# A change to a kernel

A Trainium2 kernel in raw Bass. Each change is traced through the code before it is run; then its result is given, and at the end why.

## The inputs

From the reference program:

~~~python
kernel_name = 'mk_cond_seq_d2_seqx_r4_4bc551'
~~~

The reference program's inputs, by name, type and shape:

~~~text
x: float32 [2, 1024, 288]
cond_1152: float32 [2, 288]
L0_cond_W_qkv: float32 [288, 864]
L0_cond_b_qkv: float32 [864]
L0_cond_W_proj: float32 [288, 288]
L0_cond_b_proj: float32 [288]
L0_cond_W_fc1: float32 [288, 1152]
L0_cond_b_fc1: float32 [1152]
L0_cond_W_fc2: float32 [1152, 288]
L0_cond_b_fc2: float32 [288]
L0_cond_W_ada: float32 [288, 1728]
L0_cond_b_ada: float32 [1728]
L1_cond_qkv_w: float32 [288, 864]
L1_cond_qkv_b: float32 [864]
L1_cond_proj_w: float32 [288, 288]
L1_cond_proj_b: float32 [288]
L1_cond_fc1_w: float32 [288, 1152]
L1_cond_fc1_b: float32 [1152]
L1_cond_fc2_w: float32 [1152, 288]
L1_cond_fc2_b: float32 [288]
L1_cond_ada_w: float32 [288, 1728]
L1_cond_ada_b: float32 [1728]
~~~

## The kernel

This version passes the check below. Parts that the changes do not touch are left out, as marked.

~~~python
from contextlib import ExitStack
import concourse.bass as bass
from concourse import mybir
F32 = mybir.dt.float32
F16 = mybir.dt.float16
BF16 = mybir.dt.bfloat16
ALU = mybir.AluOpType
ACT = mybir.ActivationFunctionType
AX = mybir.AxisListType
P = 128
B, L, C = 2, 1024, 288
H, D = 16, 18
FF = 4 * C
NT = B * L // P
TB = L // P
KB = 2
R = C - KB * P
EPS = 1e-6
HS, WS = 16.0, 64.0
UN = 1.0 / (HS * WS)
HG = 4
MROWS = 3 * HG
NPAIR = B * H // 2
BPAIR = H // 2
HROWS = 64
SW = 32
# ... lines 27 to 29 left out
BPARTS = -(-2 * H // PG)
NPART = 2 * BPARTS
KR = 3 * D
MR = 2
# ... lines 34 to 36 left out
RING = 5
# ... lines 38 to 40 left out
VW = 32
NW_QKV, NW_FC1, NW_FC2 = 3 * C, FF, C
def hidden_blocks_kernel(nc, x, cond, qkv_w, qkv_b, proj_w, proj_b, fc1_w, fc1_b, fc2_w, fc2_b,
                         ada_w, ada_b, identity, ones_rows, lo_rows, max_rows, zeros, out):
    gelus = [ACT.Gelu_apprx_tanh, ACT.Gelu]
    with ExitStack() as ctx:
        def sb(name, shape, dt=F32):
            return ctx.enter_context(nc.sbuf_tensor(name, shape, dt))
        def sem(name):
            return ctx.enter_context(nc.semaphore(name))
        x_sb = sb("x_sb", [P, NT, C])
        tokens = sb("tokens", [P, 10240])
        mlp_area = sb("mlp_area", [P, 16384], BF16)
        stack_area = sb("stack_area", [P, RING * 2 * L], F16)
        v_sb = sb("v_sb", [P, NT, H, D])
# ... lines 56 to 58 left out
        w_proj_area = sb("w_proj", [P, 5 * C], F16)
        w_proj = w_proj_area[:].rearrange("p (k n) -> p k n", k=5)
# ... lines 61 to 64 left out
        ada = sb("ada", [P, B, 6, C])
        fc2_bias = sb("fc2_bias", [P, C])
        ident = sb("ident", [P, P])
        ident16 = sb("ident16", [P, P], F16)
        ones_raw = sb("ones_raw", [P, R])
        ones_blk = sb("ones_blk", [P, R], F16)
        lo_row = sb("lo_row", [P, 1])
        power = sb("power", [P, 1])
        eps_pair = sb("eps_pair", [P, 2])
        bn = sb("bn", [P, 2, 6])
        mv = sb("mv", [P, 2, 2])
        mean_var = sb("mean_var", [P, NT, 2])
        rstd = sb("rstd", [P, NT])
        carrier = sb("carrier", [P, 1])
# ... lines 79 to 92 left out
        tail = tokens[:, (5 * B * L + 5 * 2 * C) // 2:]
# ... lines 94 to 105 left out
        hs = [free[:, 4 * C + C * i:5 * C + C * i].bitcast(F16).rearrange("p (s n) -> p s n", s=2)
              for i in range(2)]
        hT = [free[:, 6 * C + 320 * i:6 * C + 320 * (i + 1)].bitcast(F16).rearrange("p (k n) -> p k n", k=5)
              for i in range(2)]
        y_sb = free[:, 3520:3520 + 2 * C].rearrange("p (a n) -> p a n", a=2)
        free2 = mlp_area[:]
        h2T = free2[:, 9216:11776].bitcast(F16).rearrange("p (k n) -> p k n", k=5)
        gs = free2[:, 0:2 * FT * 512].bitcast(F16).rearrange("p (f s n) -> p f s n", f=FT, s=2)
        mlp_hs = [free2[:, 13824 + 2 * C * i:13824 + 2 * C * (i + 1)].bitcast(F16).rearrange("p (s n) -> p s n", s=2)
                  for i in range(4)]
        g_sb = [free2[:, 11776 + 1024 * i:11776 + 1024 * (i + 1)].bitcast(F32) for i in range(2)]
        free_v = v_sb[:].rearrange("p t h d -> p (t h d)")
        ada_cols = free_v[:, 2048:2048 + 2 * C].rearrange("p (r n) -> p r n", r=2)
        free3 = [mlp_area[:].bitcast(F32), tokens[:]]
# ... lines 120 to 125 stand in the diff
        def bank(i):
            return ps[:, i, :]
        HALF = 3 * C // 2
        def bank16(i, dt):
            return ps[:, i, :].bitcast(dt)
# ... lines 131 to 149 left out
        FIRST_BANKS = (4, 5, 6, 7)
        MLP_BANKS = (0, 1, 6, 7)
        HC, NPIECE, NSTEP, MT, KBUF = 32, 4, 16, 7, 3
# ... lines 153 to 169 left out
        proj_low = [w_proj_area[:, 2 * C:4 * C], free_v[:, 4224:4224 + C].bitcast(F16)]
# ... lines 171 to 193 left out
        msa_in = [sem(f"msa_in{b}") for b in range(B)]
        late_in, gate_in = sem("late_in"), sem("gate_in")
        stat_raw, stat_agg, stat_ready, rstd_ready = (sem("stat_raw"), sem("stat_agg"), sem("stat_ready"),
                                                      sem("rstd_ready"))
        xn_done = [sem(f"xn_done{i}") for i in range(3)]
        h_ready = [sem(f"h_ready{i}") for i in range(3)]
        hi_ready = [sem(f"hi_ready{i}") for i in range(3)]
        lo_ready = [sem(f"lo_ready{i}") for i in range(3)]
        turned = [sem(f"turned{i}") for i in range(3)]
        hT_ready = [sem(f"hT_ready{i}") for i in range(3)]
        qkv_mm, qk_ready, v_ready = sem("qkv_mm"), sem("qk_ready"), sem("v_ready")
# ... lines 205 to 209 left out
        max_mm, max_done, neg_done, split_done = (sem("max_mm"), sem("max_done"), sem("neg_done"),
                                                  sem("split_done"))
        parts_ready, max_turned, max_row = sem("parts_ready"), sem("max_turned"), sem("max_row")
# ... lines 213 to 218 stand in the diff
        out_done = sem("out_done")
        CONSTS = 16 * 3
        FULL, MIXED = 1, 6
        def head_rows_job(w, b, i):
            src = []
            for a in range(4):
                first, end = HC * a, HC * (a + 1)
                src.append((slice(first, first + D), w.rearrange("(r a d) n -> a d r n", r=4, a=4)[a][:, 2 * i:2 * i + 2]))
                pad = first + D
# ... lines 228 to 281 left out
        def row_orders(m):
            first, end = 126 * m, min(126 * (m + 1), 3 * C)
# ... lines 284 to 298 left out
        def loaded(l, i):
            if (l, i) in ACT_JOBS[0:QKV_JOBS]:
                return w_first[i], 16 * len(JOBS[l][i][0])
            jobs = (JOBS[0] + JOBS[1])[QKV_JOBS:NJ * l + i + 1]
# ... lines 303 to 308 stand in the diff
        EARLY_BANKS, SIDE_BANKS = (0, 1, 7, 2, 3, 4, 5, 6), (0, 1, 7)
        SCORES_FIRST = -1
        def part_rows(n):
            return min(PROWS, 2 * C - PROWS * (n % BPARTS))
        def part_place(p, x, j):
            u, g = divmod(2 * (2 * (p % BPAIR) + j) + x, PG)
            return BPARTS * (p // BPAIR) + u, D * g
        def parts_used(p):
            return sorted({part_place(p, x, j)[0] for x in range(2) for j in range(2)})
        FIRST_PAIR = [min(p for p in range(NPAIR) if n in parts_used(p)) for n in range(NPART)]
        PAIRS_OF = [[p for p in range(NPAIR) if n in parts_used(p)] for n in range(NPART)]
# ... lines 320 to 337 left out
        def plan_banks():
# ... lines 339 to 341 left out
            at = {b: ALL_SLOTS[0] for b in EARLY_BANKS}
# ... lines 343 to 353 left out
        def freed(step):
# ... lines 355 to 360 left out
            if step[0] == "O":
                return o_ready, step[1] + 1
            if step[0] == "T":
                return hT_ready[0], step[1] + 1
            if step[0] == "V":
                return v_ready, step[1] + 1
            return ada_sum, 2
        def stack_copy(p, x, j, i):
            n, first = part_place(p, x, j)
            low = i == (2 if x else 1)
            to = HROWS * j + D * i
# ... lines 372 to 379 stand in the diff
            return cols[:, :, half, :, e, :]
        def heads_of(dst, x):
            return dst.rearrange("p (h x d) -> p x h d", x=2, d=D)[:, x]
        def columns_of(src, x):
            return src[:, C * x:C * (x + 1)].rearrange("p (h d) -> p h d", d=D)
        block = ctx.enter_context(nc.Block())
        @block.sync
        def _(sp):
# ... lines 388 to 393 left out
            def store_ada(l, r):
                sp.wait_ge(ada_sum, 2 * l + r + 1)
                for g, place in enumerate(ADA_PLACES[r]):
                    sp.dma_start(ada_rows[l, :, place, :], ada_cols[SW * g:SW * g + B, r, :]).then_inc(ada_stored, 16)
                sp.wait_ge(ada_stored, 16 * (6 * l + (6 if r else 2)))
            def spread_ada(l, b, first, end, done):
                sp.dma_start(*spread_of(l, b, first, end)).then_inc(done, 16)
# ... lines 401 to 414 left out
            def load_tokens(q):
                sp.dma_start(x_sb[:, 4 * q:4 * q + 4, :], x_v[:, 4 * q:4 * q + 4, :]).then_inc(x_in[q], 16)
# ... lines 417 to 454 left out
            for b in range(B):
                spread_ada(0, b, 2, 6, late_in)
            store_maxima(0)
            for p in range(NPAIR):
                if p + 2 < NPAIR:
# ... lines 460 to 462 left out
                if p + 1 < NPAIR:
                    store_maxima(p + 1)
            sp.wait_ge(part_mm, QC * NPART)
# ... lines 466 to 472 stand in the diff
            for r in range(2):
                store_ada(1, r)
            sp.wait_ge(h_ready[0], NT)
            sp.wait_ge(proj_y, NT)
            for b in range(B):
                spread_ada(1, b, 0, 3, msa_in[b])
            sp.wait_ge(h_ready[2], NT)
            for b in range(B):
# ... lines 481 to 485 left out
            def fetch_q(i):
# ... lines 487 to 489 left out
                for a in range(4):
                    sp.dma_start(q_rows[i % 2][HC * a:HC * a + D], src[a]).then_inc(q_in[i % 2], 16)
# ... lines 492 to 499 left out
            def fetch_v(i):
# ... lines 501 to 503 left out
                for g in range(4):
                    sp.dma_start(v_rows[HC * g:HC * g + D], src[g]).then_inc(v_in, 16)
# ... lines 506 to 545 left out
        def _(pool):
# ... lines 547 to 563 left out
            def finish_weights(i):
                src = raw(0, i)
                pool.wait_ge(w_scaled, 4 * (i + 1) if i < KB else 4 * KB + 3)
# ... lines 567 to 578 left out
            def invert(t, n):
                pool.wait_ge(stat_ready, n + 1)
                nc.gpsimd.tensor_tensor(rstd[:, bass.ds(t, 1)], mean_var[:, t, 1:2],
                                        power[:], ALU.pow).then_inc(rstd_ready, 1)
            def split_part(n):
# ... lines 584 to 587 left out
                for c in range(QC):
                    cols = slice(512 * c, 512 * (c + 1))
                    pool.wait_ge(part_taken, QC * n + c + 1)
                    nc.gpsimd.tensor_copy(part_hi[n % 2][rows, cols], part_f[rows, cols]).then_inc(part_high, 1)
                    pool.wait_ge(part_high, QC * n + c + 1)
# ... lines 593 to 598 stand in the diff
                parts = max_parts[:].rearrange("p t (j q) -> p q t j", q=MR)
                pool.wait_ge(neg_done, p + 1)
                nc.gpsimd.tensor_scalar(scaled, neg, 1.0 / ONE_ROW, None, ALU.mult).then_inc(split_done, 1)
                if p:
                    pool.wait_ge(max_turned, p)
                pool.wait_ge(split_done, 2 * p + 1)
                nc.gpsimd.tensor_copy(parts[:, 0], scaled).then_inc(split_done, 1)
                pool.wait_ge(split_done, 2 * p + 2)
# ... lines 607 to 614 stand in the diff
                    pool.wait_ge(cell_wide, 2 * k)
                nc.gpsimd.tensor_tensor(cell_scale, cell_inv, pair_mask[:].unsqueeze(1).to_broadcast([P, CELLS, 2]),
                                        ALU.mult).then_inc(scale_ready, 1)
                pool.wait_ge(scale_ready, k + 1)
                e = split_cells(cells[k % 2])
                nc.gpsimd.tensor_tensor(e, e, cell_scale.unsqueeze(2).to_broadcast([P, CELLS, H, 2]), ALU.mult
# ... lines 621 to 633 left out
            def first_rstd(b):
                tiles = slice(TB * b, TB * (b + 1))
                pool.wait_ge(stat_ready, TB * (b + 1))
                nc.gpsimd.tensor_tensor(rstd[:, tiles].unsqueeze(2), mean_var[:, tiles, 1:2],
                                        power[:].unsqueeze(1).to_broadcast([P, TB, 1]), ALU.pow).then_inc(rstd_ready, TB)
# ... lines 639 to 641 left out
            nc.gpsimd.memset(flat[:, :, D + 1:VW], 0.0).then_inc(v_padded, 1)
# ... lines 643 to 646 left out
            for l in range(2):
                if l == 0:
# ... lines 649 to 651 left out
                    pool.wait_ge(ada_mm, 2)
                    for p in range(NPAIR):
                        if p + 2 in FIRST_PAIR:
# ... lines 655 to 669 stand in the diff
                            pool.wait_ge(x_mid, NT + t + 1)
                        for t in OUT_AT.get(k - 2, ()):
                            pool.wait_ge(rstd_ready, 3 * NT + t + 1)
# ... lines 673 to 678 left out
                        for t in OUT_AT.get(k, ()):
                            add_projection(1, t)
                        for t in OUT_AT.get(k - 1, ()):
                            invert(t, 3 * NT + t)
# ... lines 683 to 688 left out
                def add_mlp(t):
                    n = NT * l + t
                    pool.wait_ge(fc2_y, n + 1)
                    nc.gpsimd.tensor_tensor(y_sb[:, t % 2, :], y_sb[:, t % 2, :], ada[:, t // TB, 5, :],
                                            ALU.mult).then_inc(fc2_g, 1)
                    pool.wait_ge(fc2_g, n + 1)
                    nc.gpsimd.tensor_tensor(x_sb[:, t, :], x_sb[:, t, :], y_sb[:, t % 2, :],
                                            ALU.add).then_inc(x_new, 1)
                if l:
                    pool.wait_ge(gate_in, 16 * B)
                add_mlp(0)
                if l == 0:
# ... lines 701 to 704 left out
                    nc.gpsimd.memset(tokens[:, 0:8192], 0.0).then_inc(zeros_set, 1)
# ... lines 706 to 715 left out
        def _(dve):
# ... lines 717 to 728 left out
            def statistics(t, n):
                nc.vector.bn_stats(bn[:, 0, :], x_sb[:, t, :]).then_inc(stat_raw, 1)
                dve.wait_ge(stat_raw, n + 1)
                nc.vector.memset(carrier[:], 0.0)
                nc.vector.bn_aggr(mv[:, 0, :], bn[:, 0, :]).then_inc(stat_agg, 1)
                dve.wait_ge(stat_agg, n + 1)
                nc.vector.tensor_tensor(mean_var[:, t, :], mv[:, 0, :], eps_pair[:], ALU.add
                                        ).then_inc(stat_ready, 1)
            def normalise(ph, t, u, n, k, b, s):
                nc.vector.scalar_tensor_tensor(xn[u], x_sb[:, t, :], mean_var[:, t, 0:1], ada[:, b, s + 1, :],
                                               ALU.subtract, ALU.mult).then_inc(xn_done[ph], 1)
                dve.wait_ge(rstd_ready, k + 1)
                dve.wait_ge(xn_done[ph], n + 1)
                nc.vector.scalar_tensor_tensor(hn[u], xn[u], rstd[:, bass.ds(t, 1)], ada[:, b, s, :],
                                               ALU.mult, ALU.add).then_inc(h_ready[ph], 1)
            def low_part(ph, i, n, parts=None):
                both = parts or parts_of(ph, i)
                dve.wait_ge(hi_ready[ph], n + 1)
                nc.vector.tensor_tensor(both[:, 1, :], hn[i % 2], both[:, 0, :], ALU.subtract
                                        ).then_inc(lo_ready[ph], 1)
            def ada_round(l, r, bk):
# ... lines 750 to 756 left out
                nc.vector.scalar_tensor_tensor(cols, bank(bk)[rows, 0:C], ada_factor[rows, r:r + 1], cols,
                                               ALU.mult, ALU.add).then_inc(ada_sum, 1)
            def reduce_scores(p, t, half, j, bk):
# ... lines 760 to 762 left out
                nc.vector.reduce_max(row_max[:, p % 2, t, j, half:half + 1], bank(bk), AX.X).then_inc(max_done, 1)
# ... lines 764 to 769 left out
            def normalise_o(p, bk):
                o = bank(bk).rearrange("p (t j d) -> p t j d", j=2, d=VW)
                recip = o_recip[:].rearrange("p (t j) -> p t j", j=2)
                dve.wait_ge(o_turned, p + 1)
                if p == 0:
# ... lines 775 to 782 stand in the diff
            def split_weights(l, i):
                src, n, dst_hi, dst_lo, (done, count) = JOBS[l][i]
                dve.wait_ge(*loaded(l, i))
                if l:
                    dve.wait_ge(done, count)
                nc.vector.tensor_scalar(dst_hi, raw(l, i), WS, None, ALU.mult).then_inc(w_high, 1)
                jobs_done["high"] += 1
                dve.wait_ge(w_high, jobs_done["high"])
                if dst_lo is None:
                    nc.vector.tensor_scalar(w_mask[:, 0:n], dst_hi, lo_row[:, 0:1], None, ALU.mult
# ... lines 793 to 798 left out
            def low_weights(i):
# ... lines 800 to 807 left out
                nc.vector.scalar_tensor_tensor(dst_lo, raw(1, i), WS, dst_hi, ALU.mult, ALU.subtract
                                               ).then_inc(w_ready, 1)
            def attention():
                for s in ALL_SLOTS:
# ... lines 812 to 815 left out
                    for step in other_of(s):
                        if step[0] == "A":
                            ada_round(0, 1, BANK_OF[step])
# ... lines 819 to 824 stand in the diff
                if not peeled:
# ... lines 826 to 859 stand in the diff
                dve.wait_ge(x_new, t + 1)
                statistics(t, 2 * NT + t)
            def mlp_chunk(l, c, last):
                for f in range(FT):
                    n = FT * (4 * l + c) + f
                    if l == 0 and f in (1, 3) and (not isinstance(c, int) or c):
                        new_statistics(4 * c - 2 + f // 2)
                    if not last and f % 2 == 0:
                        i = f // 2
                        if i:
                            low_part(2, i - 1, NT * l + 4 * (c + 1) + i - 1)
                        if i < 4:
                            mlp_normalise(l, 4 * (c + 1) + i, i)
# ... lines 873 to 884 left out
                    nc.vector.scalar_tensor_tensor(gs[:, f, 1, :], g_sb[f % 2], HS, gs[:, f, 0, :],
                                                   ALU.mult, ALU.subtract).then_inc(g_split, 1)
# ... lines 887 to 891 left out
                for i in range(6 if last else 4):
                    if i < 4:
# ... lines 894 to 897 left out
                        nc.vector.scalar_tensor_tensor(y_sb[:, i % 2, :], bank(4 + i % 2)[:, 0:C], UN,
                                                       fc2_bias[:], ALU.mult, ALU.add).then_inc(fc2_y, 1)
# ... lines 900 to 974 left out
            def close_statistics(b):
                dve.wait_ge(stat_raw, TB * (b + 1))
                for t in range(TB * b, TB * (b + 1)):
                    nc.vector.bn_aggr(mean_var[:, t, :], bn_first[:, t, :]).then_inc(stat_agg, 1)
                dve.wait_ge(stat_agg, TB * (b + 1))
                nc.vector.tensor_scalar(mean_var[:, TB * b:TB * (b + 1), 1:2], mean_var[:, TB * b:TB * (b + 1), 1:2], EPS,
                                        None, ALU.add).then_inc(stat_ready, TB)
            for r, places in enumerate(ADA_PLACES):
                for g, place in enumerate(places):
                    rows = slice(SW * g, SW * (g + 1))
                    nc.vector.memset(ada_factor[rows, r:r + 1], 1.0 if place in (2, 5) else HS).then_inc(ada_consts, 1)
# ... lines 986 to 991 left out
            for l in range(2):
# ... lines 993 to 1004 left out
                else:
                    head_attention()
                    dve.wait_ge(late_in, 32 * B)
                    for i in range(6):
                        if i < 4:
                            mlp_normalise(1, i, i)
                        if 0 < i < 5:
                            low_part(2, i - 1, NT + i - 1)
                        if i > 1:
                            take_projection(1, TB + i - 2, i % 2, False)
                    for t in range(TB + 2, NT + 2):
                        mid_statistics(t - 2)
                        if TB + 4 <= t < NT:
# ... lines 1018 to 1035 stand in the diff
                    for r in range(2):
                        ada_round(1, r, 6 + r)
                    split_weights(1, 2)
                with dve.Fori(1, 3) as c:
# ... lines 1040 to 1042 left out
        def _(act):
# ... lines 1044 to 1047 left out
            act.wait_ge(cond_in, 16 * B)
            nc.scalar.activation(silu_t[:].rearrange("p (k n b) -> p k n b", k=3, b=B), cond_t[:].rearrange(
                "p (k b) -> p k b", b=B).unsqueeze(2).to_broadcast([96, 3, SW // B, B]), ACT.Silu).then_inc(silu_ready, 1)
            act.wait_ge(ada_sum, 1)
            for g, place in enumerate(ADA_PLACES[0]):
                nc.scalar.dma_start(ada_rows[0, :, place, :], ada_cols[SW * g:SW * g + B, 0, :]).then_inc(ada_stored, 16)
            steps = [0]
            def scale_weights(l, i):
# ... lines 1056 to 1066 left out
                else:
                    chain(nc.scalar.activation(w_mask[:, 0:NW_QKV], src, ACT.Copy))
                    chain(nc.scalar.activation(w_mask[:, 0:NW_QKV], w_mask[:, 0:NW_QKV], ACT.Copy,
                                               scale=lo_row[:, 0:1]))
# ... lines 1071 to 1084 left out
            def take_rows(i, m):
# ... lines 1086 to 1090 left out
                for first, end, order in orders:
# ... lines 1092 to 1095 left out
                    taken = nc.scalar.activation(dst, src, ACT.Copy, scale=UN)
# ... lines 1097 to 1107 left out
            def take_columns(t, bk):
                act.wait_ge(turned[0], NT + t + 1)
                if t % PT_ == 0 and t > PT_:
                    act.wait_ge(rows_mm, MT * (1 if t == 2 * PT_ else 3))
                nc.scalar.activation(head_columns(t), bank16(bk, F16)[:, 0:5 * P].rearrange(
                    "p (k t a) -> p k a t", k=5, a=4), ACT.Copy).then_inc(hT_ready[0], 1)
            def exponents_of_cells(k):
                act.wait_ge(cell_sub, k + 1)
                nc.scalar.activation(cells[k % 2], cells[k % 2], ACT.Exp, scale=D ** -0.5).then_inc(cell_exp, 1)
# ... lines 1117 to 1141 left out
            def high_part(ph, i, n, gap, parts=None):
                act.wait_ge(h_ready[ph], n + 1)
                if gap:
                    act.wait_ge(turned[ph], n + 1 - gap)
                nc.scalar.activation((parts or parts_of(ph, i))[:, 0, :], hn[i % 2], ACT.Copy).then_inc(hi_ready[ph], 1)
            def take_v(t, bk):
                if t == 0:
# ... lines 1149 to 1155 stand in the diff
                                     ACT.Copy).then_inc(hT_ready[ph], 1)
            def take_part(n, c, bk):
                rows = slice(0, part_rows(n))
# ... lines 1159 to 1161 left out
                nc.scalar.activation(part_f[rows, 512 * c:512 * (c + 1)], bank(bk)[rows], ACT.Copy, scale=QS * UN
                                     ).then_inc(part_taken, 1)
            def take_maxima(p, bk):
# ... lines 1165 to 1169 left out
                nc.scalar.activation(max_rows_sb, bank16(bk, F16)[0:2 * MR, :], ACT.Copy).then_inc(max_row, 1)
            def exponents(p, n):
# ... lines 1172 to 1174 left out
                for c in range(QC):
# ... lines 1176 to 1178 left out
                    nc.scalar.activation(
                        probs[:, n % 2, 2 * c:2 * c + 2, :].rearrange("p h n -> p (h n)"),
                        ps[:, 2 + 2 * c:4 + 2 * c, :].rearrange("p b n -> p (b n)"),
                        ACT.Exp, scale=D ** -0.5 / (QS * QS)).then_inc(probs_ready, 1)
            def copy_o(p):
# ... lines 1184 to 1186 left out
                nc.scalar.activation(o_cols[:, p % 2, :], bank(6), ACT.Copy).then_inc(o_copied, 1)
            def attention():
                for s in ALL_SLOTS:
# ... lines 1190 to 1193 left out
                    for step in other_of(s):
                        if step[0] == "V":
                            take_v(step[1], BANK_OF[step])
# ... lines 1197 to 1210 stand in the diff
                    n = FT * (4 * l + c) + f
                    act.wait_ge(fc1_mm, n + 1)
                    if l or not isinstance(c, int) or c or f > 1:
                        act.wait_ge(g_split, n if f == 0 else n - 1)
                    nc.scalar.activation(g_sb[f % 2], bank(2 + f % 2), gelus[l], scale=UN).then_inc(g_ready, 1)
                    if f == 0 and (l or not isinstance(c, int) or c):
                        act.wait_ge(fc2_mm, NT * l + 4 * c)
                    act.wait_ge(g_ready, n + 1)
                    nc.scalar.activation(gs[:, f, 0, :], g_sb[f % 2], ACT.Copy, scale=HS).then_inc(g_hi, 1)
                    if l and isinstance(c, int) and c == 0 and f + 1 in JOB_TURNS:
                        high_weights(JOB_TURNS[f + 1])
                    if not last and f % 2 == 1:
                        high_part(2, f // 2, NT * l + t1 + f // 2, 4)
                    if last and l == 0 and f == 0:
                        act.wait_ge(turned[2], NT)
# ... lines 1226 to 1242 left out
            for l in range(2):
                if l == 0:
                    for t in range(-1, NT + 2):
                        if 0 <= t < NT:
                            high_part(0, t % 2, t, 2 if t > 1 else 0)
                        if 0 <= t - 2 < NT:
                            take_hT(0, t % 2, t - 2, hT_all[:, :, (t - 2) * P:(t - 1) * P])
# ... lines 1250 to 1253 left out
                        if t == STORE_AT:
                            act.wait_ge(part_done, 1)
                            for j in range(2):
# ... lines 1257 to 1275 stand in the diff
                    for i in range(4):
                        high_part(2, i, NT + i, 4)
                    for i in range(4):
                        take_hT(2, MLP_BANKS[i], NT + i, h2T[:, :, P * i:P * (i + 1)])
                mlp_chunk(l, 0, False)
                with act.Fori(1, 3) as c:
# ... lines 1282 to 1284 left out
        def _(pe):
            def turn(ph, u, n, first, parts=None, banks=2):
                pe.wait_ge(lo_ready[ph], n + 1)
                if not first:
                    pe.wait_ge(hT_ready[ph], n + 1 - banks)
                at = bank16(u, F16)
                both = parts or hs[u]
                for s in range(2):
                    for k in range(KB):
                        blk = KB * s + k
                        nc.tensor.transpose(at[:, blk * P:(blk + 1) * P], both[:, s, k * P:(k + 1) * P], ident16[:])
                for i, part in enumerate((both[:, 0, KB * P:C], both[:, 1, KB * P:C], both[:, 0, KB * P:C],
                                          ones_blk[:])):
                    mm = nc.tensor.transpose(at[R * i:R * (i + 1), 4 * P:5 * P], part, ident16[:])
                mm.then_inc(turned[ph], 1)
            PRODUCTS = [(0, 0), (2, 0), (0, 2), (1, 1), (3, 1), (1, 3), (4, 4)]
            def cell_scores(k):
# ... lines 1302 to 1310 left out
                for m in range(4):
                    for g in range(4):
                        at = 4 * g + m
                        mm = nc.tensor.matmul(bank(4 + k % 2)[HC * g:HC * (g + 1), P * m:P * (m + 1)],
# ... lines 1315 to 1318 left out
            def cell_values(k):
# ... lines 1320 to 1326 left out
                at = bank(6 + k % 2).rearrange("p (m x g) -> p m g x", m=4, g=4)
                for m in range(4):
                    for a in range(4):
                        mm = nc.tensor.matmul(at[HC * a:HC * (a + 1), m], v_cells[i % 2][:, 16 * a + 4 * j + m, :],
                                              p_wide[:, 4 * m + a], start=True, stop=True)
                mm.then_inc(ev_mm, 1)
            def rows_mms(i, m):
                n = MT * i + m
                first, end = 126 * m, min(126 * (m + 1), 3 * C)
# ... lines 1336 to 1339 left out
                for x, (a, w) in enumerate(PRODUCTS):
                    mm = nc.tensor.matmul(bank(2 + n % 2)[0:end - first, :], w_qkv[:, w, first:end], piece_columns(i)[:, a, :],
                                          start=(x == 0), stop=(x == len(PRODUCTS) - 1))
                mm.then_inc(rows_mm, 1)
            def out_mms(t):
# ... lines 1345 to 1355 left out
                for x, (r, s, part) in enumerate(steps):
                    mm = nc.tensor.matmul(bank(2 + t % 2)[:, 0:C], attn[b][:, s, r, cols],
# ... lines 1358 to 1375 left out
            def value_mms(t, bk):
                for i, (a, w) in enumerate(PRODUCTS):
                    mm = nc.tensor.matmul(bank(bk)[:, 0:C], hT_all[:, a, t * P:(t + 1) * P], w_v[:, w, :],
                                          start=(i == 0), stop=(i == len(PRODUCTS) - 1))
                mm.then_inc(v_mm, 1)
            def part_mms(n, c, bk, first, end):
                t0 = L * (n // BPARTS) + 512 * c
                row, rows = PROWS * (n % BPARTS), part_rows(n)
                for i in range(first, end):
                    a, w = PRODUCTS[i]
                    mm = nc.tensor.matmul(bank(bk)[0:rows], w_qk[:, w, row:row + rows], hT_all[:, a, t0:t0 + 512],
# ... lines 1387 to 1396 left out
            def turn_maxima(p, bk):
                pe.wait_ge(parts_ready, p + 1)
                for t in range(TB):
                    mm = nc.tensor.transpose(bank16(bk, F16)[0:2 * MR, t * P:(t + 1) * P], max_parts[:, t, :],
                                             ident16[:])
                mm.then_inc(max_turned, 1)
            def turn_o(p, bk):
                pe.wait_ge(o_copied, p + 1)
                o = bank(bk).rearrange("p (c q n) -> p q c n", c=QC, q=TB // QC)
                for q in range(TB // QC):
                    mm = nc.tensor.transpose(o[:, q], o_cols[:, p % 2, q * P:(q + 1) * P], ident[:])
                mm.then_inc(o_turned, 1)
            def scores(p, n, c):
# ... lines 1410 to 1414 left out
                for j in range(2):
                    rows = slice(HROWS * j, HROWS * j + SR)
                    mm = nc.tensor.matmul(bank(2 + 2 * c + j), stacks[rows, p % RING, 1, n * P:(n + 1) * P],
                                          stacks[rows, p % RING, 0, c * 512:(c + 1) * 512], start=True, stop=True)
                mm.then_inc(scores_ready, 1)
            def weigh(p, n):
# ... lines 1421 to 1423 left out
                for c in range(QC):
                    for j in range(2):
                        at = VW * (2 * c + j)
                        mm = nc.tensor.matmul(bank(6)[at:at + VW, :],
# ... lines 1428 to 1430 left out
            def conditioning(l, r, bk):
                pe.wait_ge(*ada_loads(l, r))
                for k in range(3):
                    for g in range(len(ADA_PLACES[r])):
                        mm = nc.tensor.matmul(bank(bk)[SW * g:SW * (g + 1), 0:C], silu_t[:, SW * k:SW * (k + 1)],
# ... lines 1436 to 1438 left out
            def side(steps):
                for step in steps:
# ... lines 1441 to 1443 left out
                    if step[0] == "V":
                        pe.wait_ge(hT_ready[0], step[1] + 1)
# ... lines 1446 to 1457 left out
            def attention():
                for s in ALL_SLOTS:
                    maxima, part = maxima_of(s), part_of(s)
# ... lines 1461 to 1469 left out
                    if s == SCORES_FIRST:
                        pe.wait_ge(v_ready, NT)
# ... lines 1472 to 1475 left out
                    if SCORES_FIRST <= s < NPAIR * SLOTS - 1:
                        scores(*divmod(s + 1, SLOTS), 0)
                    side(maxima[2:3])
                    if SCORES_FIRST <= s < NPAIR * SLOTS - 1:
                        scores(*divmod(s + 1, SLOTS), 1)
                    side(maxima[3:4])
                weigh(NPAIR - 1, SLOTS - 1)
# ... lines 1483 to 1501 stand in the diff
                    n = FT * (4 * l + c) + f
                    if isinstance(c, int) and c == 0 and f < 2:
                        pe.wait_ge(proj_y, NT * (l + 1) - 1 + f)
                    elif l or not isinstance(c, int) or c or f > 1:
                        pe.wait_ge(g_ready, n if f == 0 else n - 1)
                    for i, (a, w) in enumerate(PRODUCTS):
                        mm = nc.tensor.matmul(bank(2 + f % 2), w_fc1[:, w, f * P:(f + 1) * P], h2T[:, a, :],
                                              start=(i == 0), stop=(i == len(PRODUCTS) - 1))
                    mm.then_inc(fc1_mm, 1)
                if not last:
                    if l == 0 and not isinstance(c, int):
# ... lines 1513 to 1515 left out
                if last and l == 0:
                    pe.wait_ge(hT_ready[2], NT)
# ... lines 1518 to 1522 left out
                for i in range(4):
# ... lines 1524 to 1526 left out
                    for f in range(FT):
                        for a, w in ((0, 0), (1, 0), (0, 1)):
                            mm = nc.tensor.matmul(bank(4 + i % 2)[:, 0:C], gs[:, f, a, i * P:(i + 1) * P],
                                                  w_fc2[:, w, f, :], start=(f == 0 and (a, w) == (0, 0)),
                                                  stop=(f == FT - 1 and (a, w) == (0, 1)))
                    mm.then_inc(fc2_mm, 1)
# ... lines 1533 to 1546 left out
            for l in range(2):
                if l == 0:
                    for t in range(NT):
                        turn(0, t % 2, t, t < 2)
                        if t in PARTS_AT:
# ... lines 1552 to 1554 left out
                            pe.wait_ge(hT_ready[0], TB // 2 * (c + 1))
                            part_mms(0, c, 6 + c, 0, len(PRODUCTS))
                    attention()
                else:
                    head_attention()
                    pe.wait_ge(hT_ready[0], 2 * NT)
                    for t in range(TB, TB + 4):
                        out_mms(t)
                    for i in range(4):
                        turn(2, MLP_BANKS[i], NT + i, True, mlp_hs[i])
                    for t in range(TB + 4, NT):
# ... lines 1566 to 1584 stand in the diff
                    pe.wait_ge(hT_ready[2], 8)
                    for r in range(2):
                        conditioning(1, r, 6 + r)
                with pe.Fori(1, 3) as c:
# ... lines 1589 to 1624 left out
~~~

## The check

Each version is built for the chip and then run in the instruction-level simulator with its race detector on. The run must end, and the outputs must be finite and agree with the reference within bounds. A version can fail by a data race, a semaphore race, a deadlock, NaN or inf, wrong values, a read of memory that it has not written, or a refusal by the build. The simulator fills memory that was never written with NaN and refuses most reads of bytes that still belong to an earlier tile.

## Change 1, to the kernel above

~~~diff
--- before.py
+++ after.py
@@ -120,6 +120,11 @@
         ada_w_sb = [f[0:96, 0:3 * 6 * C].rearrange("p (k n) -> p k n", k=3) for f in free3]
         bn_first = free_v[:, 0:6 * NT].rearrange("p (t n) -> p t n", n=6)
         raw_first = [free_v[:, 6 * NT + NW_QKV * i:6 * NT + NW_QKV * (i + 1)] for i in range(2)]
+        att_parts = v_sb[:].rearrange("p t h d -> p t (h d)").bitcast(F16).rearrange("p t (s n) -> p t s n", s=2)
+        o_flat = [tail[:, 2 * L + L // 2 + 2 * C // 2 * i:2 * L + L // 2 + C * (i + 1)] for i in range(2)]
+        freed_cols = tokens[:, 3 * 6 * C:5 * B * L // 2 + 5 * C]
+        hT_att = [freed_cols[:, 320 * i:320 * (i + 1)].bitcast(F16).rearrange("p (k n) -> p k n", k=5) for i in range(2)]
+        y_att = freed_cols[:, 640:640 + 2 * C].rearrange("p (a n) -> p a n", a=2)
         def parts_of(ph, i):
             return mlp_hs[i] if ph == 2 else hs[i]
         ps = ctx.enter_context(nc.psum_tensor("ps", [P, 8, 512], F32))
@@ -213,6 +218,7 @@
         scores_ready, probs_ready, pv_done = sem("scores_ready"), sem("probs_ready"), sem("pv_done")
         o_copied, o_turned, recip_done, o_ready = (sem("o_copied"), sem("o_turned"), sem("recip_done"),
                                                    sem("o_ready"))
+        att_high, att_split = sem("att_high"), sem("att_split")
         proj_mm, proj_y, x_mid = sem("proj_mm"), sem("proj_y"), sem("x_mid")
         fc1_mm, g_ready, g_hi, g_split = sem("fc1_mm"), sem("g_ready"), sem("g_hi"), sem("g_split")
         fc2_mm, fc2_y, fc2_g, x_new = sem("fc2_mm"), sem("fc2_y"), sem("fc2_g"), sem("x_new")
@@ -303,6 +309,7 @@
             return w_in, 16 * sum(len(job[0]) for job in jobs)
         SLOTS = KT
         NS = TB * 2 * 2
+        TAIL_TILES = 0
         S_LEAD, M_LEAD, P_LEADS, O_LAG = 12, 3, (24, 20), SLOTS + 1
         ALL_SLOTS = range(SLOTS - P_LEADS[0], NPAIR * SLOTS)
         HOLD = {"S": 0.45, "P": 1.3, "M": 1.2, "O": 2.0, "V": 0.6, "A": 1.0}
@@ -372,8 +379,13 @@
             return stacks[to:to + D, p % RING, x, :], (part_lo if low else part_hi)[n % 2][first:first + D, :]
         def stacked(p):
             return stack_in[p % RING], 16 * 12 * (p // RING + 1)
-        def attended(l, t):
-            return v_sb[:, t, :, 0:D]
+        def pair_parts(p, x):
+            t0, first = TB * (p // BPAIR), 2 * D * (p % BPAIR)
+            return att_parts[:, t0:t0 + TB, x, first:first + 2 * D]
+        def pair_values(p):
+            return o_flat[p % 2].rearrange("p (t n) -> p t n", t=TB)
+        def attention_split(t):
+            return att_split, NPAIR // 2 if t < TB else NPAIR
         def attn_cells(b, s, k):
             half, e = k // 4 % 2, k % 4
             cols = attn[b][:, s].rearrange("p r (h f t e g) -> p (r h) f t e g", h=H, f=2, t=2, e=4)
@@ -466,7 +478,7 @@
             for r in range(2):
                 load_ada(1, r)
             load_weights(1, 0, 1)
-            sp.wait_ge(lo_ready[1], NT)
+            sp.wait_ge(turned[1], NT)
             for r in range(2):
                 load_ada_bias(1, r)
             load_weights(1, 1, QKV_JOBS)
@@ -593,6 +605,12 @@
                     last = nc.gpsimd.tensor_tensor(part_lo[n % 2][rows, cols], part_f[rows, cols],
                                                    part_hi[n % 2][rows, cols], ALU.subtract)
                 last.then_inc(part_done, 1)
+            def split_attended(p):
+                pool.wait_ge(o_ready, p + 1)
+                nc.gpsimd.tensor_copy(pair_parts(p, 0), pair_values(p)).then_inc(att_high, 1)
+                pool.wait_ge(att_high, p + 1)
+                nc.gpsimd.tensor_tensor(pair_parts(p, 1), pair_values(p), pair_parts(p, 0), ALU.subtract
+                                        ).then_inc(att_split, 1)
             def split_maxima(p):
                 neg = neg_max[:].rearrange("p (t j) -> p t j", j=2)
                 scaled = neg_scaled[:].rearrange("p (t j) -> p t j", j=2)
@@ -607,8 +625,13 @@
                 nc.gpsimd.tensor_tensor(parts[:, 1], scaled, parts[:, 0], ALU.subtract).then_inc(parts_ready, 1)
             def add_projection(l, t):
                 pool.wait_ge(proj_y, NT * l + t + 1)
-                nc.gpsimd.tensor_tensor(x_sb[:, t, :], x_sb[:, t, :], y_sb[:, t % 2, :], ALU.add
+                y = y_sb if l else y_att
+                nc.gpsimd.tensor_tensor(x_sb[:, t, :], x_sb[:, t, :], y[:, t % 2, :], ALU.add
                                         ).then_inc(x_mid, 1)
+            def invert_two(t, n):
+                pool.wait_ge(stat_ready, n + 2)
+                nc.gpsimd.tensor_tensor(rstd[:, t:t + 2].unsqueeze(2), mean_var[:, t:t + 2, 1:2],
+                                        power[:].unsqueeze(1).to_broadcast([P, 2, 1]), ALU.pow).then_inc(rstd_ready, 2)
             def scale_cells(k):
                 pool.wait_ge(cell_recip, k + 1)
                 if k:
@@ -655,15 +678,16 @@
                             split_part(FIRST_PAIR.index(p + 2))
                         if p + 1 < NPAIR:
                             split_maxima(p + 1)
+                        if p:
+                            split_attended(p - 1)
                         if 0 <= p - FIRST_JOB < NJ - QKV_JOBS:
                             split_weights(0, QKV_JOBS + p - FIRST_JOB, QKV_JOBS + p - FIRST_JOB + 1)
-                    add_projection(0, 0)
-                    add_projection(0, 1)
-                    with pool.Fori(2, NT) as t:
-                        add_projection(0, t)
-                        invert(t - 2, NT + t - 2)
-                    for t in (NT - 2, NT - 1):
-                        invert(t, NT + t)
+                    for t in range(0, NT + 4, 2):
+                        if t < NT:
+                            add_projection(0, t)
+                            add_projection(0, t + 1)
+                        if t > 3:
+                            invert_two(t - 4, NT + t - 4)
                 else:
                     for k in range(1, NSTEP + 2):
                         for t in OUT_AT.get(k - 1, ()):
@@ -775,8 +799,9 @@
                     dve.wait_ge(ada_stored, 16 * 6)
                 nc.vector.reciprocal(recip.unsqueeze(3), o[:, :, :, D:D + 1]).then_inc(recip_done, 1)
                 dve.wait_ge(recip_done, p + 1)
-                t0, h = TB * (p // BPAIR), 2 * (p % BPAIR)
-                nc.vector.tensor_tensor(v_sb[:, t0:t0 + TB, h:h + 2, 0:D], o[:, :, :, 0:D],
+                if p > 1:
+                    dve.wait_ge(att_split, p - 1)
+                nc.vector.tensor_tensor(pair_values(p).rearrange("p t (j d) -> p t j d", j=2), o[:, :, :, 0:D],
                                         recip.unsqueeze(3).to_broadcast([P, TB, 2, D]), ALU.mult
                                         ).then_inc(o_ready, 1)
             jobs_done = {"high": 0, "masked": 0}
@@ -819,6 +844,7 @@
                         if step[0] == "O":
                             normalise_o(step[1], BANK_OF[step])
                 normalise_o(NPAIR - 1, 7)
+                last_low()
             def take_projection(l, t, u, peeled):
                 n = NT * l + t
                 dve.wait_ge(proj_mm, n + 1)
@@ -826,34 +852,17 @@
                     dve.wait_ge(x_mid, n - 1)
                 elif l:
                     dve.wait_ge(x_new, NT)
-                nc.vector.scalar_tensor_tensor(y_sb[:, u, :], bank(2 + u)[:, 0:C], UN, ada[:, t // TB, 2, :],
-                                               ALU.mult, ALU.mult).then_inc(proj_y, 1)
-            def proj_low(l, t, u):
-                dve.wait_ge(hi_ready[1], NT * l + t + 1)
-                nc.vector.scalar_tensor_tensor(hs[u][:, 1, :].rearrange("p (h d) -> p h d", d=D),
-                                               attended(l, t), HS,
-                                               hs[u][:, 0, :].rearrange("p (h d) -> p h d", d=D),
-                                               ALU.mult, ALU.subtract).then_inc(lo_ready[1], 1)
-            def proj_step(l, s, u):
-                def inside(lag):
-                    return not isinstance(s, int) or 0 <= s - lag < NT
-                n = 2 * NT * l + NT + s - 5
-                if inside(5):
-                    dve.wait_ge(x_mid, NT * l + s - 4)
-                    nc.vector.bn_stats(bn[:, 0, :], x_sb[:, s - 5, :]).then_inc(stat_raw, 1)
-                if inside(0):
-                    proj_low(l, s, u)
-                if inside(5):
-                    dve.wait_ge(stat_raw, n + 1)
-                if inside(3):
-                    take_projection(l, s - 3, 1 - u, isinstance(s, int) and s - 3 < 2)
-                elif inside(5):
-                    nc.vector.memset(carrier[:], 0.0)
-                if inside(5):
-                    nc.vector.bn_aggr(mv[:, 0, :], bn[:, 0, :]).then_inc(stat_agg, 1)
-                    dve.wait_ge(stat_agg, n + 1)
-                    nc.vector.tensor_tensor(mean_var[:, s - 5, :], mv[:, 0, :], eps_pair[:], ALU.add
-                                            ).then_inc(stat_ready, 1)
+                y = y_sb if l else y_att
+                nc.vector.scalar_tensor_tensor(y[:, u, :], bank(2 + u if l or t >= TAIL_TILES else 1)[:, 0:C], UN,
+                                               ada[:, t // TB, 2, :], ALU.mult, ALU.mult).then_inc(proj_y, 1)
+            def last_low():
+                p = NPAIR - 1
+                dve.wait_ge(att_high, p + 1)
+                nc.vector.tensor_tensor(pair_parts(p, 1), pair_values(p), pair_parts(p, 0), ALU.subtract
+                                        ).then_inc(att_split, 1)
+            def first_mid_statistics(t):
+                dve.wait_ge(x_mid, t + 1)
+                statistics(t, NT + t)
             def mlp_normalise(l, t, i):
                 normalise(2, t, i % 2, NT * l + t, 2 * NT * l + NT + t, t // TB, 3)
             def new_statistics(t):
@@ -1018,18 +1027,17 @@
                             take_projection(1, t, t % 2, False)
                 if l == 0:
                     dve.wait_ge(late_in, 16 * B)
-                    for t in range(6):
-                        proj_step(l, t, t % 2)
-                    with dve.Fori(3, TB - 2) as i:
-                        for u in range(2):
-                            proj_step(l, 2 * i + u, u)
-                    for t in range(NT - 4, NT + 5):
-                        proj_step(l, t, t % 2)
-                        i = t - (NT - 4)
-                        if 1 < i < 6:
-                            low_part(2, i - 2, NT * l + i - 2)
-                        if i < 4:
-                            mlp_normalise(l, i, i)
+                    for t in range(TAIL_TILES, NT + 4):
+                        if 2 <= t < NT + 2:
+                            first_mid_statistics(t - 2)
+                        if t < NT:
+                            take_projection(0, t, t % 2, t < 2)
+                        i = t - (NT - 2)
+                        if 0 <= i - 1 < 4:
+                            low_part(2, i - 1, i - 1)
+                        if 0 <= i < 4:
+                            mlp_normalise(0, i, i)
+                    low_part(2, 3, 3)
                 dve.wait_ge(fc2_bias_in, 16 * (l + 1))
                 mlp_chunk(l, 0, False)
                 if l == 0:
@@ -1149,7 +1157,7 @@
                     act.wait_ge(ada_mm, 1)
                 act.wait_ge(v_mm, t + 1)
                 nc.scalar.activation(v_pad[:, t, :, 0:D], bank(bk)[:, 0:C].rearrange("p (h d) -> p h d", d=D),
-                                     ACT.Copy, scale=UN).then_inc(v_ready, 1)
+                                     ACT.Copy, scale=HS * UN).then_inc(v_ready, 1)
             def take_hT(ph, u, n, dst):
                 act.wait_ge(turned[ph], n + 1)
                 nc.scalar.activation(dst, bank16(u, F16)[:, 0:5 * P].rearrange("p (k n) -> p k n", k=5),
@@ -1197,14 +1205,12 @@
                         if step[0] == "M":
                             take_maxima(step[1], BANK_OF[step])
                 copy_o(NPAIR - 1)
-            def proj_step(l, s, u):
-                if not isinstance(s, int) or s < NT:
-                    if not isinstance(s, int) or l or s > 1:
-                        act.wait_ge(turned[1], NT * l + s - 1)
-                    nc.scalar.activation(hs[u][:, 0, :].rearrange("p (h d) -> p h d", d=D), attended(l, s),
-                                         ACT.Copy, scale=HS).then_inc(hi_ready[1], 1)
-                if not isinstance(s, int) or s:
-                    take_hT(1, 1 - u, NT * l + s - 1, hT[1 - u])
+            def last_high():
+                p = NPAIR - 1
+                act.wait_ge(o_ready, NPAIR)
+                nc.scalar.activation(pair_parts(p, 0), pair_values(p), ACT.Copy).then_inc(att_high, 1)
+            def take_attended(t):
+                take_hT(1, t % 2, t, hT_att[t % 2])
             def mlp_chunk(l, c, last):
                 t1 = 4 * (c + 1)
                 for f in range(FT):
@@ -1257,19 +1263,16 @@
                                 for i in range(3):
                                     nc.scalar.dma_start(*stack_copy(0, 0, j, i)).then_inc(stack_in[0], 16)
                     attention()
-                    act.wait_ge(o_ready, NPAIR)
-                    for t in range(2):
-                        proj_step(l, t, t)
-                    with act.Fori(1, TB - 2) as i:
-                        for u in range(2):
-                            proj_step(l, 2 * i + u, u)
-                    for i in range(6):
-                        if i < 5:
-                            proj_step(l, NT - 4 + i, i % 2)
-                        if 0 < i < 5:
-                            high_part(2, i - 1, NT * l + i - 1, 0)
-                        if i > 1:
-                            take_hT(2, FIRST_BANKS[i - 2], NT * l + i - 2, h2T[:, :, P * (i - 2):P * (i - 1)])
+                    for t in range(TAIL_TILES, NT + 5):
+                        if t == max(2, TAIL_TILES):
+                            last_high()
+                        if t < NT:
+                            take_attended(t)
+                        i = t - (NT - 1)
+                        if 0 <= i < 4:
+                            high_part(2, i, i, 0)
+                        if 1 < i < 6:
+                            take_hT(2, FIRST_BANKS[i - 2], i - 2, h2T[:, :, P * (i - 2):P * (i - 1)])
                 else:
                     head_attention()
                     act.wait_ge(proj_mm, NT + TB)
@@ -1483,19 +1486,28 @@
                 for b in SIDE_BANKS:
                     pe.wait_ge(*freed(LAST_USERS[b]))
                 turn_o(NPAIR - 1, 7)
-            def proj_mms(l, t, u, first):
-                n = NT * l + t
-                pe.wait_ge(hT_ready[1], n + 1)
-                if not first:
-                    pe.wait_ge(proj_y, n - 1)
+            def turn_attended(t, bk, taken):
+                pe.wait_ge(*attention_split(t))
+                if taken:
+                    pe.wait_ge(hT_ready[1], taken)
+                at = bank16(bk, F16)
+                both = att_parts[:, t]
+                for s in range(2):
+                    for k in range(KB):
+                        blk = KB * s + k
+                        nc.tensor.transpose(at[:, blk * P:(blk + 1) * P], both[:, s, k * P:(k + 1) * P], ident16[:])
+                for i, part in enumerate((both[:, 0, KB * P:C], both[:, 1, KB * P:C], both[:, 0, KB * P:C],
+                                          ones_blk[:])):
+                    mm = nc.tensor.transpose(at[R * i:R * (i + 1), 4 * P:5 * P], part, ident16[:])
+                mm.then_inc(turned[1], 1)
+            def proj_mms(t, bk):
+                pe.wait_ge(hT_ready[1], t + 1)
+                if t > 1:
+                    pe.wait_ge(proj_y, t - 1)
                 for i, (a, w) in enumerate(PRODUCTS):
-                    mm = nc.tensor.matmul(bank(2 + u)[:, 0:C], hT[u][:, a, :], w_proj[:, w, :],
+                    mm = nc.tensor.matmul(bank(bk)[:, 0:C], hT_att[t % 2][:, a, :], w_proj[:, w, :],
                                           start=(i == 0), stop=(i == len(PRODUCTS) - 1))
                 mm.then_inc(proj_mm, 1)
-            def proj_step(l, s, u):
-                if not isinstance(s, int) or s > 1:
-                    proj_mms(l, s - 2, u, isinstance(s, int) and s < 4)
-                turn(1, u, NT * l + s, isinstance(s, int) and s < 2)
             def mlp_chunk(l, c, last):
                 pe.wait_ge(hT_ready[2], NT * l + 4 * (c + 1))
                 for f in range(FT):
@@ -1566,19 +1578,13 @@
                         out_mms(t)
                 if l == 0:
                     pe.wait_ge(w_ready, PROJ_JOBS)
-                    for t in range(4):
-                        proj_step(l, t, t % 2)
-                    with pe.Fori(2, TB - 2) as i:
-                        for u in range(2):
-                            proj_step(l, 2 * i + u, u)
+                    for t in range(TAIL_TILES, NT + 2):
+                        if t < NT:
+                            turn_attended(t, t % 2, max(0, t - 1))
+                        if t >= TAIL_TILES + 2:
+                            proj_mms(t - 2, 2 + t % 2)
                     for i in range(4):
-                        proj_step(l, NT - 4 + i, i % 2)
-                        if i > 1:
-                            turn(2, FIRST_BANKS[i - 2], NT * l + i - 2, True, mlp_hs[i - 2])
-                    for u in range(2):
-                        proj_mms(l, NT - 2 + u, u, False)
-                    for i in (2, 3):
-                        turn(2, FIRST_BANKS[i], NT * l + i, True, mlp_hs[i])
+                        turn(2, FIRST_BANKS[i], i, True, mlp_hs[i])
                 pe.wait_ge(w_ready, NJ + HEAD_JOBS + 3 if l else NJ)
                 mlp_chunk(l, 0, False)
                 if l == 0:
~~~

### Trace

1. The hunks in order.
- Views: `att_parts` (fp16 hi/lo over `v_sb`), `o_flat` in `tail`, `hT_att` and `y_att` in `freed_cols`.
- Semaphores `att_high`, `att_split`; constant `TAIL_TILES = 0`.
- Helpers `pair_parts`, `pair_values`, `attention_split` replace `attended`.
- SP waits on `turned[1]` instead of `lo_ready[1]`.
- Pool: `split_attended`, `invert_two`, `add_projection` on `y_att`, and a new tail loop.
- DVE: `normalise_o` writes `pair_values`; adds `last_low` and `first_mid_statistics`; new tail loop with `low_part(2, ...)`.
- ACT: V scale becomes `HS * UN`; adds `last_high` and `take_attended`; new tail loop.
- PE: `turn_attended` (banks 0, 1), `proj_mms` (banks 2, 3), then `turn(2, ...)` in banks 4 to 7.

2. Shapes. `v_sb` holds 16*288 = 4608 fp32 per partition. As fp16 each tile is 576 = 2*288, so `(s n)` with s=2 fits. `o_flat[0]` is `tail[2560:2848]` and `o_flat[1]` is `tail[2848:3136]`. `tail` starts at 5120+1440 = 6560 and has 3680 columns. 288 = 8*36, so `pair_values` fits. `freed_cols` is `tokens[5184:6560]`, 1376 columns; `hT_att` takes 640 and `y_att` 576, ending at 1216. The other names in `tail` are defined on left-out lines, so that aliasing stays open.

3. Does `att_parts` overwrite `ada_cols` (free_v 2048:2624, tiles 7 to 9) too early? DVE keeps `dve.wait_ge(ada_stored, 16 * 6)` at p == 0 before `o_ready`, and pool waits `o_ready`. At the other end, the reload behind `load_ada_bias(1, r)` waits `turned[1] >= 16`, which the last transpose of each tile carries, so all reads of `att_parts` are over.

4. Scale. `proj_low` multiplied by HS. Now V carries HS, the sum column D does not, so `o * recip` is HS times the value. The two sides agree.

5. `o_flat` reuse. `normalise_o(p)` waits `att_split >= p-1`, so pair p-2 has been split. For p=2 that is 1, from pair 0. For p=15 it is 14, from pair 13. Slot 1 is then free; slot 0 may still be in use by pair 14, which does not conflict.

6. `att_high` counting. Pool runs `split_attended(p - 1)` for p=1..15, so pairs 0..14: 15 increments. ACT's `last_high` gives the sixteenth after `o_ready >= 16`. Could ACT's increment meet pool's `pool.wait_ge(att_high, 15)`? `o_ready` = 16 needs only `att_split >= 14`, hence pair 13. ACT also passes `take_attended(0)` and `(1)` first, which need `turned[1]` and so `att_split >= 8`. No printed line orders pool's copy for pair 14 before `last_high`. With 14 pool increments plus ACT's, the wait for 15 could open while pool's copy of pair 14 is unfinished. This is a possible semaphore race. In a normal schedule pair 14's copy finishes long before pair 15 has been weighed, turned and normalised, so the value actually seen would be pool's own. DVE's wait for 16 needs every increment.

7. `att_split`. Pool gives 15 and `last_low` one. Tiles 0..7 wait 8; `last_low` cannot come before pair 13, so those 8 are pool's. Tiles 8..15 wait 16, all of them.

8. PE and ACT tail. `turn_attended(t)` waits `hT_ready[1] >= t-1`: t=2 waits 1, t=15 waits 14, so bank t%2 has been read. `hT_att[t%2]` rewritten by `take_attended(t)` follows `turned[1] >= t+1`; PE issued `proj_mms(t-3)` before that transpose, but `proj_mms(t-2)` reads the same slot and comes after it at iteration t. Iteration t issues `turn_attended(t)` then `proj_mms(t-2)`, both with index parity t. Can ACT overwrite `hT_att[t%2]` while `proj_mms(t-2)` reads it?

9. For t=2: `turn_attended(2)` increments `turned[1]` to 3. ACT's `take_attended(2)` waits only 3, then writes `hT_att[0]`. PE's next work is `proj_mms(0)`, reading `hT_att[0]` for tile 0. It waits `hT_ready[1] >= 1`, already true. No wait holds ACT until `proj_mm >= 1`. At t=2 `last_high` precedes `take_attended(2)`, which only delays it; at t=3, 4 and on nothing intervenes. The removed code ran `proj_mms(l, s - 2, ...)` before `turn(1, u, ...)`, so `turned[1]` for tile s followed the products of tile s-2, since matmuls complete in program order. The new order reverses the pair. This is an unordered write of `hT_att[t % 2]` by ACT against a matmul read on PE, present for every t from 2 to 15. In the middle, t=8: `turned[1]` = 9 releases ACT while `proj_mms(6)`, seven matmuls, is just starting.

10. DVE tail. `range(0, 20)` with `i = t - 14`: `low_part` runs at t=15, 16, 17, 18 for indices 0, 1, 2, 3. After the loop `low_part(2, 3, 3)` runs again. Its wait `hi_ready[2] >= 4` is already met, so it rewrites `mlp_hs[3][:, 1]`. PE's `turn(2, 7, 3, ...)` waits `lo_ready[2] >= 4`, reached by the first copy, so its transposes read those bytes beside the second write. `lo_ready[2]` also ends at 5, so the next chunk's `turn` for n=6 can pass before its low part is written. A second data race.

11. Pool tail. t=0..18 by 2; `invert_two(0, 16)` at t=4 waits `stat_ready >= 18`, and statistics for tiles 0, 1 need `x_mid` 1 and 2. The last, `invert_two(14, 30)`, waits 32. At DVE t=14 `mlp_normalise(0,0,0)` waits `rstd_ready >= 17`, supplied at pool t=4. No cycle shows: DVE t=15 needs `x_mid` 14, from pool's pair 12, 13, needing `proj_y` 14, already issued.

12. Weighing. Two memory races have no ordering line: `hT_att` (ACT write against PE read, from t=2) and the doubled `low_part` on `mlp_hs[3]`. Both are present on every schedule in the sense of ordering, and the first comes early in the projection tail. The `att_high` ambiguity sits nearby but depends on pool lagging by about a pair. The forecast is a data race, with the semaphore race as the main alternative.

Verdict before the run: it fails with a data race (chance of passing: 3 in 100).

### Result

The version failed with a semaphore race.

~~~text
SemaphoreRace: Activation (I-5152) increments semaphore 212:att_high from 15 to 16 and is not ordered after Pool (I-974)'s wait for it >= 15, which can be met by Pool (I-972) (incremented it to 15) and also by this update: on hardware the wait may pass after either.
~~~

## Trying a fix

Step 6 found it: Activation I-5152 is `last_high`, Pool I-972 pair 14's copy, I-974 its wait for `att_high` 15. `last_high` needs `att_split` at 15, which Pool raises after that wait. Steps 9 and 10 name two unordered accesses still open: `hT_att` and the repeated `low_part`.

~~~diff
--- before.py
+++ after.py
@@ -1038,5 +1038,4 @@
                         if 0 <= i < 4:
                             mlp_normalise(0, i, i)
-                    low_part(2, 3, 3)
                 dve.wait_ge(fc2_bias_in, 16 * (l + 1))
                 mlp_chunk(l, 0, False)
@@ -1209,6 +1208,9 @@
                 p = NPAIR - 1
                 act.wait_ge(o_ready, NPAIR)
+                act.wait_ge(att_split, NPAIR - 1)
                 nc.scalar.activation(pair_parts(p, 0), pair_values(p), ACT.Copy).then_inc(att_high, 1)
             def take_attended(t):
+                if t > 1:
+                    act.wait_ge(proj_mm, t - 1)
                 take_hT(1, t % 2, t, hT_att[t % 2])
             def mlp_chunk(l, c, last):
~~~

Pool's fifteenth `att_split` increment follows its wait for `att_high` 15, so ACT's increment now comes after that wait. `proj_mm >= t - 1` holds the write of `hT_att` until `proj_mms(t - 2)` has read it, and PE reaches those products without `take_attended(t)`, so no cycle appears. `lo_ready[2]` gets four increments before the first chunk. The remaining risk is an aliasing fault in `tail` or `freed_cols` that left-out lines would decide. Chance of passing: 80 in 100.

The patched version passed the check.

The run confirms that `last_high`'s increment is now ordered; it was simulated, not run on a chip. The semaphore race is cured with slightly more order than needed: "needs `att_split` at 15" is too strong, since a wait for `att_high` 15 would do. ACT's copy now also follows Pool's subtract for pair 14, which the rule does not ask for. The `hT_att` wait and the dropped `low_part` agree with the code; no run tested either alone.

## Why change 1 failed

A wait for at least a count does not tell which increments made it up. An increment outside that count is safe when it is ordered after the wait, or after the increments that the wait counted. `o_ready` 16 gives neither here: through `normalise_o(15)` it proves only pair 13 split.

Before the change, ACT alone raised `hi_ready[1]` and DVE alone raised `lo_ready[1]` in these lines, so no second engine could help meet a wait.

Damage on a chip is unclear. Pool's copy and subtract cover the same partitions. The Trainium skill's page "GPSIMD Engine Reference" names stale reads where a different core wrote the bytes, and says that each core finishes its share before it starts the next instruction.

The trace in hindsight. Step 6 found this exact pair and the arithmetic. It then leaned on timing: "the value actually seen would be pool's own". Step 12 demoted it as one that "depends on pool lagging". The check asks whether the increment is ordered, so no lag is needed.

On ACT, `last_high()` stands before `take_attended(2)`, the first write that can meet the `hT_att` race. Step 9 noted this order, but step 12 and the verdict did not use it and put the data race first.

The two data races of steps 9 and 10 hold by the code, but the run stopped before reporting either. The counts in steps 5, 7 and 11 stand on recount.

To carry over. When two engines increment one semaphore, compare each increment with every wait on that semaphore that does not count it. If it could help meet such a wait, and no line orders it after that wait or after the increments the wait counts, this check refuses it, however unlikely the timing.
